# A change to a kernel

A Trainium2 kernel in Tile for eight cores. Each change is traced through the code before it is run; then its result is given, and at the end why.

## The inputs

From the reference program:

~~~python
kernel_name = 'mk_recurrent_d1_jaxref_r4_57ef6a'
~~~

The reference program's inputs, by name, type and shape, before any split over the cores:

~~~text
L0_attn_x: bfloat16 [4, 1024, 256]
L0_attn_Wq: bfloat16 [256, 1024]
L0_attn_bq: bfloat16 [1024]
L0_attn_Wkv: bfloat16 [256, 256]
L0_attn_bkv: bfloat16 [256]
L0_attn_Wo: bfloat16 [1024, 256]
L0_ffn_router_w: bfloat16 [256, 8]
L0_ffn_router_b: bfloat16 [8]
L0_ffn_w1: bfloat16 [8, 256, 1024]
L0_ffn_b1: bfloat16 [8, 1024]
L0_ffn_w2: bfloat16 [8, 1024, 256]
L0_ffn_b2: bfloat16 [8, 256]
~~~

## The kernel

This version passes the check below.

~~~python
import math
import ml_dtypes
import numpy as np
import concourse.bass as bass
import concourse.tile as tile
from concourse import libnrt, mybir
dt = mybir.dt
AF = mybir.ActivationFunctionType
ALU = mybir.AluOpType
AX = mybir.AxisListType
BF, F16, F32, I32, U32 = dt.bfloat16, dt.float16, dt.float32, dt.int32, dt.uint32
T, D, H, HD, E, FF = 1024, 256, 8, 128, 8, 1024
NB = T // 128
CAP = 512
SCALE = 1.0 / math.sqrt(HD)
NEG = -1.0e30
def input_shard_spec():
    return {"L0_attn_x": (("core_a", "core_b"), None, None)}
def _tables():
    pos = np.arange(T, dtype=np.float32)[:, None]
    inv = np.exp(-math.log(10000.0) * np.arange(0, HD, 2, dtype=np.float32) / HD).astype(np.float32)
    ang = pos * inv[None, :]
    pe = np.zeros((T, HD), np.float32)
    pe[:, 0::2] = np.sin(ang)
    pe[:, 1::2] = np.cos(ang)
    blk = pe.reshape(NB, 64, 2, HD).transpose(0, 2, 1, 3)
    pe_k = np.ascontiguousarray(blk.reshape(T, HD).T).astype(np.float16)
    pe_q = np.stack([np.ascontiguousarray(blk[:, h].reshape(512, HD).T) for h in range(2)]).astype(np.float16)
    r = np.arange(64)
    ktok = (2 * r[None, :] + np.arange(2)[:, None]).reshape(128)
    mask = np.zeros((2, 128, 192), np.float32)
    for h in range(2):
        m = np.where(ktok[None, :] > (2 * r + h)[:, None], NEG, 0.0)
        mask[h, :, 0:128] = np.concatenate([m, m])
        mask[h, :, 128:192] = m.T
    return pe_k, pe_q, mask.astype(ml_dtypes.bfloat16)
def kernel(tc, ins, outs):
    nc = tc.nc
    out = outs[0]
    x = ins["L0_attn_x"]
    pid = nc.partition_id()
    half = pid % 2
    pe_k_np, pe_q_np, mask_np = _tables()
    pe_k_d = nc.inline_tensor(pe_k_np, name="pe_k_table")
    pe_q_d = nc.inline_tensor(pe_q_np, name="pe_q_table")
    mask_d = nc.inline_tensor(mask_np, name="mask_table")
    with (
        tc.sbuf_pool(name="const", bufs=1) as cp,
        tc.sbuf_pool(name="work", bufs=2) as wp,
        tc.tile_pool(name="dr", bufs=1, space=bass.MemoryType.DRAM) as dp,
        tc.psum_pool(name="ps_v", bufs=3) as ps_v,
        tc.psum_pool(name="ps_t", bufs=1) as ps_t,
    ):
        V = nc.vector
        ps_s_cm = tc.psum_pool(name="ps_s", bufs=2)
        ps_s = ps_s_cm.__enter__()
        xk = cp.tile([128, NB, D], BF, name="xk", tag="ba")
        xv = x[0].rearrange("(g j r s) d -> g s r j d", g=2, r=64, s=2)
        for g in (1, 0):
            for s in range(2):
                eng = nc.sync if s == 0 else nc.scalar
                eng.dma_start(out=xk[64 * s:64 * s + 64, 4 * g:4 * g + 4, :], in_=xv[g, s])
        vec = cp.tile([128, 128], BF, name="vec")
        V.memset(vec[:], 0.0)
        wact = cp.tile([128, 1], F32, name="wact")
        V.memset(wact[:], 0.0)
        nc.scalar.activation(wact[:], wact[:], AF.Exp)
        wkv = cp.tile([128, 2, 256], BF, name="wkv")
        nc.sync.dma_start(out=wkv[:], in_=ins["L0_attn_Wkv"][:, :].rearrange("(k p) n -> p k n", p=128))
        wq = cp.tile([128, 2, 1024], BF, name="wq", tag="bb")
        nc.sync.dma_start(out=wq[:], in_=ins["L0_attn_Wq"][:, :].rearrange("(k p) n -> p k n", p=128))
        nc.scalar.dma_start(out=vec[0:8, :], in_=ins["L0_attn_bq"][:].rearrange("(a b) -> a b", b=128))
        nc.scalar.dma_start(out=vec[8:10, :], in_=ins["L0_attn_bkv"][:].rearrange("(a b) -> a b", b=128))
        nc.scalar.dma_start(out=vec[10:74, :], in_=ins["L0_ffn_b1"][:, :].rearrange("e (a b) -> (e a) b", b=128))
        nc.scalar.dma_start(out=vec[74:90, :], in_=ins["L0_ffn_b2"][:, :].rearrange("e (a b) -> (e a) b", b=128))
        peq = cp.tile([128, 512], F16, name="peq")
        nc.sync.dma_start(out=peq[:], in_=pe_q_d[bass.ds(half, 1)].rearrange("s p n -> (s p) n"))
        pek = cp.tile([128, T], F16, name="pek")
        nc.sync.dma_start(out=pek[:], in_=pe_k_d[:, :])
        xo = cp.tile([128, 4, D], BF, name="xo")
        nc.sync.dma_start(out=xo[:], in_=x[0].rearrange("(t p s) d -> s p t d", p=128, s=2)[bass.ds(half, 1)].rearrange("s p t d -> (s p) t d"))
        maskb = cp.tile([128, 192], BF, name="maskb")
        nc.sync.dma_start(out=maskb[:], in_=mask_d[bass.ds(half, 1)].rearrange("s p n -> (s p) n"))
        rw = cp.tile([128, 2, E], BF, name="rw")
        nc.sync.dma_start(out=rw[:], in_=ins["L0_ffn_router_w"][:, :].rearrange("(k p) e -> p k e", p=128))
        bvb = cp.tile([128, HD], BF, name="bvb")
        nc.sync.dma_start(out=bvb[:], in_=ins["L0_attn_bkv"][HD:2 * HD].partition_broadcast(128))
        rb = cp.tile([128, E], BF, name="rb")
        nc.sync.dma_start(out=rb[:], in_=ins["L0_ffn_router_b"][:].partition_broadcast(128))
        wo = cp.tile([128, H, D], BF, name="wo")
        w1 = cp.tile([128, E, 2, FF], BF, name="w1")
        w2 = cp.tile([128, E, 8, D], BF, name="w2")
        nc.sync.dma_start(out=wo[:], in_=ins["L0_attn_Wo"][:, :].rearrange("(h p) n -> p h n", p=128))
        for e in range(E):
            nc.sync.dma_start(out=w1[:, e], in_=ins["L0_ffn_w1"][e].rearrange("(k p) n -> p k n", p=128))
            nc.sync.dma_start(out=w2[:, e], in_=ins["L0_ffn_w2"][e].rearrange("(c p) n -> p c n", p=128))
        warm = cp.tile([128, 512], BF, name="warm")
        V.memset(warm[:], 0.0)
        wps0 = ps_t.tile([128, 512], F32, name="wps0", tag="pt")
        for i in range(26):
            nc.tensor.matmul(wps0[:], lhsT=warm[:, 0:128], rhs=warm[:], start=True, stop=True)
        mhalf = cp.tile([128, 12], F32, name="mhalf")
        nc.gpsimd.memset(mhalf[:], -0.5)
        id16 = cp.tile([128, 128], F16, name="id16")
        nc.gpsimd.memset(id16[:], 1.0)
        nc.gpsimd.affine_select(out=id16[:], in_=id16[:], pattern=[[-1, 128]], compare_op=ALU.is_equal, fill=0.0, base=0, channel_multiplier=1)
        idb = cp.tile([128, 128], BF, name="idb")
        V.tensor_copy(out=idb[:], in_=id16[:])
        mv = cp.tile([128, 12, 2], F32, name="mv")
        rstd = cp.tile([128, 12], F32, name="rstd")
        xn = cp.tile([128, NB, D], F16, name="xn", tag="bc")
        xno = cp.tile([128, 4, D], BF, name="xno")
        def ln_stats(src, base):
            for j in range(4):
                st = wp.tile([128, 6], F32, name="st", bufs=4)
                V.bn_stats(out=st[:], in_=src[:, j, :])
                V.bn_aggr(out=mv[:, base + j, :], in_=st[:])
            ve = wp.tile([128, 4], F32, name="ve")
            V.tensor_scalar(out=ve[:], in0=mv[:, base:base + 4, 1], scalar1=1e-5, scalar2=None, op0=ALU.add)
            nc.gpsimd.tensor_tensor(out=rstd[:, base:base + 4], in0=ve[:], in1=mhalf[:, base:base + 4], op=ALU.pow)
        def ln_apply(src, dst, base):
            for j in range(4):
                V.tensor_scalar(out=dst[:, j, :], in0=src[:, j, :], scalar1=mv[:, base + j, 0:1], scalar2=rstd[:, base + j:base + j + 1], op0=ALU.subtract, op1=ALU.mult)
        for g in (1, 0):
            ln_stats(xk[:, 4 * g:4 * g + 4, :], 4 * g)
        xnT = cp.tile([128, 2, T], F16, name="xnT", tag="bd")
        kT = cp.tile([128, T], F16, name="kT")
        v = cp.tile([128, NB, HD + 1], BF, name="v")
        nc.gpsimd.memset(v[:, :, HD:HD + 1], 1.0)
        vps = ps_v.tile([128, 128], BF, name="vps", tag="pv")
        nc.tensor.transpose(vps[:], vec[:], idb[:])
        vt = cp.tile([128, 128], F32, name="vt")
        ones = cp.tile([128, 128], BF, name="ones")
        nc.gpsimd.memset(ones[:], 1.0)
        maskT = cp.tile([128, H, 64], BF, name="maskT")
        nc.gpsimd.tensor_copy(out=maskT[:], in_=maskb[:, 128:192].unsqueeze(1).to_broadcast([128, H, 64]))
        q16 = cp.tile([128, NB, H, 64], F16, name="q16")
        h64 = half * 64
        def kproj(g):
            kp = ps_v.tile([128, 512], F32, name="kp", tag="pv")
            for k in range(2):
                nc.tensor.matmul(kp[:], lhsT=wkv[:, k, 0:128], rhs=xnT[:, k, 512 * g:512 * g + 512], start=(k == 0), stop=(k == 1))
            V.scalar_tensor_tensor(out=kT[:, 512 * g:512 * g + 512], in0=kp[:], scalar=vt[:, 8:9], in1=pek[:, 512 * g:512 * g + 512], op0=ALU.add, op1=ALU.add)
        def qproj(g, mode):
            for h2 in range(4):
                if mode == "pe":
                    qp = ps_s.tile([128, 2, 512], F32, name="qp", tag="sp")
                else:
                    qp = ps_v.tile([128, 2, 256], F32, name="qp", tag="pv")
                for a in range(2):
                    hd = 2 * h2 + a
                    act = mode == "pe" and a == 1
                    qv = qp[:, a, 0:256].rearrange("p (m c) -> p m c", c=64)
                    for k in range(2):
                        nc.tensor.matmul(qv, lhsT=wq[:, k, 128 * hd:128 * hd + 128], rhs=xnT[:, k, 512 * g:512 * g + 512].rearrange("p (m c) -> p m c", c=128)[:, :, bass.ds(h64, 64)], start=(k == 0), stop=(k == 1 and not act))
                    if act:
                        nc.tensor.matmul(qp[:, a, 0:256], lhsT=id16[:], rhs=peq[:, 256 * g:256 * g + 256], start=False, stop=True)
                        nc.scalar.activation(q16[:, 4 * g:4 * g + 4, hd, :], qv, AF.Identity, bias=vt[:, hd:hd + 1])
                    else:
                        V.scalar_tensor_tensor(out=q16[:, 4 * g:4 * g + 4, hd, :], in0=qv, scalar=vt[:, hd:hd + 1], in1=peq[:, 256 * g:256 * g + 256].rearrange("p (m c) -> p m c", c=64), op0=ALU.add, op1=ALU.add)
        def vproj(g):
            vp = ps_v.tile([128, 4, 128], F32, name="vp", tag="pv")
            for j in range(4):
                for k in range(2):
                    nc.tensor.matmul(vp[:, j, :], lhsT=xnT[:, k, 512 * g + 128 * j:512 * g + 128 * j + 128], rhs=wkv[:, k, 128:256], start=(k == 0), stop=(k == 1))
            V.tensor_tensor(out=v[:, 4 * g:4 * g + 4, 0:HD], in0=vp[:], in1=bvb[:].unsqueeze(1).to_broadcast([128, 4, HD]), op=ALU.add)
        for g in (1, 0):
            ln_apply(xk[:, 4 * g:4 * g + 4, :], xn[:, 4 * g:4 * g + 4, :], 4 * g)
            tp = ps_v.tile([128, 2, 512], F16, name="tp", tag="pv")
            for j in range(4):
                for k in range(2):
                    nc.tensor.transpose(tp[:, k, 128 * j:128 * j + 128], xn[:, 4 * g + j, 128 * k:128 * k + 128], id16[:])
            if g == 1:
                V.tensor_copy(out=vt[:], in_=vps[:])
            for k in range(2):
                eng = V.tensor_copy if k == 0 else nc.scalar.copy
                eng(xnT[:, k, 512 * g:512 * g + 512], tp[:, k, :])
            if g == 1:
                qproj(1, "pe")
        kproj(0)
        kproj(1)
        aT = cp.tile([128, 4, H, 128], BF, name="aT")
        s_sb = cp.tile([128, 4, D], BF, name="s_sb")
        rcall = cp.tile([128, 7, 4], F32, name="rcall")
        negc = cp.tile([128, 1], F32, name="negc")
        steps = []
        for m in range(NB - 1, 0, -1):
            js = list(range(m + 1))
            for i in range(0, m + 1, 2):
                steps.append((m, js[i:i + 2]))
        sidx = {m: [i for i, st_ in enumerate(steps) if st_[0] == m] for m in range(1, NB)}
        pts, pvs = {}, {}
        def scores(i):
            m, js = steps[i]
            sp = ps_s.tile([128, 2, 512], F32, name="sp")
            qv = q16[:, m, :, :].rearrange("p a c -> p (a c)")
            for a, j in enumerate(js):
                nc.tensor.matmul(sp[:, a, :], lhsT=kT[:, 128 * j:128 * j + 128], rhs=qv, start=True, stop=(j != m))
                if j == m:
                    nc.tensor.matmul(sp[:, a, :], lhsT=idb[:], rhs=maskT[:].rearrange("p a c -> p (a c)"), start=False, stop=True)
            if i == 0:
                cm = cp.tile([128, 1], BF, name="cm")
                V.tensor_reduce(out=cm[:], in_=sp[:, 0, :], op=ALU.max, axis=AX.X)
                cps = ps_t.tile([128, 1], F32, name="cps", tag="pt")
                nc.tensor.matmul(cps[:], lhsT=ones[:], rhs=cm[:], start=True, stop=True)
                V.tensor_scalar(out=negc[:], in0=cps[:], scalar1=-1.06 * SCALE / 128.0, scalar2=None, op0=ALU.mult)
            if js[0] == 0:
                pts[m] = wp.tile([128, NB, 512], BF, name="pt", tag="hh")
            n = len(js)
            nc.scalar.activation(pts[m][:, js[0]:js[0] + n, :], sp[:, 0:n, :], AF.Exp, bias=negc[:, 0:1], scale=SCALE)
        def values(m, u):
            p = u // 2
            if u % 2 == 0:
                pvs[m, p] = ps_v.tile([128, 2, HD + 1], F32, name=f"pv{p}", tag="pv")
            pv = pvs[m, p]
            for j in range(m + 1):
                nc.tensor.matmul(pv[:, u % 2, :], lhsT=pts[m][:, j, 128 * u:128 * u + 128], rhs=v[:, j, :], start=(j == 0), stop=(j == m))
            if u % 2 == 1:
                rc = rcall[:, m - 1, 2 * p:2 * p + 2]
                V.reciprocal(out=rc, in_=pv[:, :, HD])
                an = wp.tile([128, 2, HD], BF, name=f"an{p}", bufs=2)
                V.tensor_tensor(out=an[:], in0=pv[:, :, 0:HD], in1=rc.unsqueeze(2).to_broadcast([128, 2, HD]), op=ALU.mult)
                ans.setdefault(m, []).append(an)
        ans = {}
        def flush(m):
            tp = ps_t.tile([128, 4, 128], BF, name="atp", tag="pt")
            for u in range(4):
                nc.tensor.transpose(tp[:, u, :], ans[m][u // 2][:, u % 2, :], idb[:])
            t, q = m // 2, m % 2
            V.tensor_copy(out=aT[:, t, :, 64 * q:64 * q + 64], in_=tp[:].rearrange("p u (h c) -> p (u h) c", h=2))
        def exact_unit(m, hp, pT):
            n = 128 * (m + 1)
            sp = ps_s.tile([128, T], F32, name="spx", tag="sp")
            lhsT = q16[:, m, 2 * hp:2 * hp + 2, :].rearrange("p a c -> p (a c)")
            for c0 in range(0, n, 512):
                w = min(512, n - c0)
                nc.tensor.matmul(sp[:, c0:c0 + w], lhsT=lhsT, rhs=kT[:, c0:c0 + w], start=True, stop=(c0 + w != n))
            nc.tensor.matmul(sp[:, n - 128:n], lhsT=idb[:], rhs=maskb[:, 0:128], start=False, stop=True)
            nm = wp.tile([128, 1], F32, name="nm", bufs=4)
            V.tensor_reduce(out=nm[:], in_=sp[:, 0:n], op=ALU.max, axis=AX.X, negate=True)
            V.tensor_scalar(out=nm[:], in0=nm[:], scalar1=SCALE, scalar2=None, op0=ALU.mult)
            w = 1024 if m else 128
            pr = wp.tile([128, w], F16, name=f"pr{w}", tag="a1" if m else "pr", bufs=1 if m else 4)
            sm = wp.tile([128, 1], F32, name="sm", bufs=4)
            nc.scalar.activation(pr[:, 0:n], sp[:, 0:n], AF.Exp, bias=nm[:, 0:1], scale=SCALE, accum_out=sm[:])
            rc = wp.tile([128, 1], F32, name="rc", bufs=4)
            V.reciprocal(out=rc[:], in_=sm[:])
            V.tensor_scalar(out=pr[:, 0:n], in0=pr[:, 0:n], scalar1=rc[:, 0:1], scalar2=None, op0=ALU.mult)
            return pr
        def exact_t(m, hp, pr, pT):
            tp = ps_t.tile([128, NB, 128], F16, name="ptp", tag="pt")
            for j in range(m + 1):
                nc.tensor.transpose(tp[:, j, :], pr[:, 128 * j:128 * j + 128], id16[:])
            V.tensor_copy(out=pT[:, 0:m + 1, 128 * hp:128 * hp + 128], in_=tp[:, 0:m + 1, :])
        def exact_v(m, pT):
            ap_ = ps_v.tile([128, H, 64], F32, name="ap_", tag="pv")
            for j in range(m + 1):
                nc.tensor.matmul(ap_[:].rearrange("p h c -> p (h c)"), lhsT=v[:, j, 0:HD], rhs=pT[:, j, :], start=(j == 0), stop=(j == m))
            t, q = m // 2, m % 2
            V.tensor_copy(out=aT[:, t, :, 64 * q:64 * q + 64], in_=ap_[:])
        def attn_exact(m):
            pT = cp.tile([128, NB, 512], F16, name="pT", tag="ct")
            for hp in range(4):
                exact_t(m, hp, exact_unit(m, hp, pT), pT)
            exact_v(m, pT)
        S4 = [128, 4, E]
        R = {}
        def router_a():
            R["tri"] = tri = cp.tile([128, 128], BF, name="tri")
            nc.gpsimd.affine_select(out=tri[:], in_=ones[:], pattern=[[1, 128]], compare_op=ALU.is_gt, fill=0.0, base=0, channel_multiplier=-1)
            R["io8"] = io8 = cp.tile([128, E], F32, name="io8")
            nc.gpsimd.iota(io8[:], pattern=[[1, E]], base=0, channel_multiplier=0, allow_small_or_imprecise_dtypes=True)
            R["iot"] = iot = cp.tile([128, T], F16, name="iot")
            nc.gpsimd.iota(iot[:], pattern=[[1, T]], base=0, channel_multiplier=0, allow_small_or_imprecise_dtypes=True)
            ln_stats(xo[:], 8)
            op_ = ps_v.tile([128, 2, 512], BF, name="op_", tag="pv")
            for t in range(4):
                for k in range(2):
                    nc.tensor.transpose(op_[:, k, 128 * t:128 * t + 128], xo[:, t, 128 * k:128 * k + 128], idb[:])
            xoT = cp.tile([128, 2, 512], BF, name="xoT", tag="fin")
            V.tensor_copy(out=xoT[:], in_=op_[:])
            rp = ps_v.tile([128, 5, E], F32, name="rp", tag="pv")
            for k in range(2):
                nc.tensor.matmul(rp[:, 4, :], lhsT=ones[:], rhs=rw[:, k, :], start=(k == 0), stop=(k == 1))
            for t in range(4):
                for k in range(2):
                    nc.tensor.matmul(rp[:, t, :], lhsT=xoT[:, k, 128 * t:128 * t + 128], rhs=rw[:, k, :], start=(k == 0), stop=(k == 1))
            rs_ = cp.tile([128, 5, E], F32, name="rs_")
            V.tensor_copy(out=rs_[:], in_=rp[:])
            lg = cp.tile(S4, F32, name="lg")
            tmp = cp.tile(S4, F32, name="tmp")
            V.tensor_tensor(out=tmp[:], in0=rs_[:, 4:5, :].to_broadcast(S4), in1=mv[:, 8:12, 0:1].to_broadcast(S4), op=ALU.mult)
            V.tensor_tensor(out=lg[:], in0=rs_[:, 0:4, :], in1=tmp[:], op=ALU.subtract)
            V.tensor_tensor(out=lg[:], in0=lg[:], in1=rstd[:, 8:12].unsqueeze(2).to_broadcast(S4), op=ALU.mult)
            V.tensor_tensor(out=lg[:], in0=lg[:], in1=rb[:].unsqueeze(1).to_broadcast(S4), op=ALU.add)
            R["mx"] = mx = cp.tile([128, 4, 8], F32, name="mx")
            ix = cp.tile([128, 4, 8], U32, name="ix")
            for t in range(4):
                V.max(out=mx[:, t, :], in_=lg[:, t, :])
                V.max_index(out=ix[:, t, :], in_max=mx[:, t, :], in_values=lg[:, t, :])
            ixf = cp.tile([128, 4, 2], F32, name="ixf")
            V.tensor_copy(out=ixf[:], in_=ix[:, :, 0:2])
            R["oh"] = oh = [cp.tile(S4, F32, name=f"oh{i}") for i in range(2)]
            for i in range(2):
                V.tensor_tensor(out=oh[i][:], in0=io8[:].unsqueeze(1).to_broadcast(S4), in1=ixf[:, :, i:i + 1].to_broadcast(S4), op=ALU.is_equal)
            R["keep"] = keep = cp.tile(S4, BF, name="keep")
            V.tensor_tensor(out=keep[:], in0=oh[0][:], in1=oh[1][:], op=ALU.add)
            ln_apply(xo[:], xno[:], 8)
        def router_b():
            keep, oh, tri = R["keep"], R["oh"], R["tri"]
            cpz = ps_v.tile([128, 5, E], F32, name="cpz", tag="pv")
            for t in range(4):
                for u in range(t):
                    nc.tensor.matmul(cpz[:, t, :], lhsT=ones[:], rhs=keep[:, u, :], start=(u == 0), stop=False)
                nc.tensor.matmul(cpz[:, t, :], lhsT=tri[:], rhs=keep[:, t, :], start=(t == 0), stop=True)
            for t in range(4):
                nc.tensor.matmul(cpz[:, 4, :], lhsT=ones[:], rhs=keep[:, t, :], start=(t == 0), stop=(t == 3))
            sc = [cp.tile([128, 16], F32, name=f"sc{i}") for i in range(4)]
            for i in range(4):
                nc.gpsimd.memset(sc[i][:], 0.0)
            V.tensor_copy(out=sc[0][:, 8:16], in_=cpz[:, 4, :])
            for i in range(3):
                V.tensor_tensor(out=sc[i + 1][:, 8:16], in0=sc[i][:, 8:16], in1=sc[i][:, 8 - (1 << i):16 - (1 << i)], op=ALU.add)
            R["ni"] = ni = cp.tile([128, 16], I32, name="ni")
            base = sc[3][:, 7:15]
            pos = cp.tile(S4, F32, name="pos")
            V.tensor_tensor(out=pos[:], in0=cpz[:, 0:4, :], in1=base.unsqueeze(1).to_broadcast(S4), op=ALU.add)
            R["pf"], R["si"] = [], []
            for i in range(2):
                V.tensor_tensor(out=oh[i][:], in0=oh[i][:], in1=pos[:], op=ALU.mult)
                pf = cp.tile([128, 4], F32, name=f"pf{i}")
                V.tensor_reduce(out=pf[:], in_=oh[i][:], op=ALU.add, axis=AX.X)
                si = cp.tile([128, 4], U32, name=f"si{i}")
                V.tensor_copy(out=si[:], in_=pf[:])
                R["pf"].append(pf)
                R["si"].append(si)
            sent = []
            for t in range(4):
                for i in range(2):
                    d = nc.gpsimd.indirect_dma_start(out=xdr[:, :], out_offset=bass.IndirectOffsetOnAxis(ap=R["si"][i][:, t:t + 1], axis=0), in_=xno[:, t, :], in_offset=None)
                    for p in sent:
                        tc.declare_no_dep(d.ins, p.ins, reason="the slots of all scatters are distinct rows")
                    sent.append(d)
            for i in range(2):
                nc.gpsimd.memset(yTe[i][:], 0.0)
            nc.gpsimd.memset(xsT[:, :, T:], 0.0)
            V.tensor_scalar(out=ni[:, 0:8], in0=sc[0][:, 8:16], scalar1=1.0, scalar2=None, op0=ALU.max)
            V.tensor_copy(out=ni[:, 8:16], in_=base)
            R["xg"] = xg = cp.tile([128, 8, D], BF, name="xg", tag="ba")
            rd = nc.sync.dma_start(out=xg[:], in_=xdr[:, :].rearrange("(c p) d -> p c d", p=128))
            for p in sent:
                tc.add_manual_dep(rd.ins, p.ins.name, mybir.DependencyInfo(mybir.DependencyClass.Sync, mybir.DependencyReason.DATA), reason="reads the rows of every scatter")
            mx = R["mx"]
            gd = cp.tile([128, 4], F32, name="gd")
            V.tensor_tensor(out=gd[:], in0=mx[:, :, 1], in1=mx[:, :, 0], op=ALU.subtract)
            ge = cp.tile([128, 4], F32, name="ge")
            nc.scalar.activation(ge[:], gd[:], AF.Exp)
            R["g"] = g = [cp.tile([128, 4], F32, name=f"g{i}") for i in range(2)]
            V.tensor_scalar(out=g[0][:], in0=ge[:], scalar1=1.0, scalar2=None, op0=ALU.add)
            V.reciprocal(out=g[0][:], in_=g[0][:])
            V.tensor_tensor(out=g[1][:], in0=g[0][:], in1=ge[:], op=ALU.mult)
        ct = cp.tile([128, 4, T], F16, name="ct", tag="ct")
        cs = cp.tile([128, 8, 4, 128], F16, name="cs")
        def gate_rows(t):
            a1 = wp.tile([128, T], F16, name="a1", bufs=1)
            V.tensor_scalar(out=ct[:, t, :], in0=R["iot"][:], scalar1=R["pf"][0][:, t:t + 1], scalar2=R["g"][0][:, t:t + 1], op0=ALU.is_equal, op1=ALU.mult)
            V.tensor_scalar(out=a1[:], in0=R["iot"][:], scalar1=R["pf"][1][:, t:t + 1], scalar2=R["g"][1][:, t:t + 1], op0=ALU.is_equal, op1=ALU.mult)
            V.tensor_tensor(out=ct[:, t, :], in0=ct[:, t, :], in1=a1[:], op=ALU.add)
        def gate_cols(i):
            tp = ps_v.tile([128, 2, 4, 128], F16, name="ctp", tag="pv")
            for a in range(2):
                for t in range(4):
                    nc.tensor.transpose(tp[:, a, t, :], ct[:, t, 256 * i + 128 * a:256 * i + 128 * a + 128], id16[:])
            V.tensor_copy(out=cs[:, 2 * i:2 * i + 2], in_=tp[:])
        xsT = cp.tile([128, 2, T + CAP], BF, name="xsT")
        yT = cp.tile([128, 2, T + CAP], BF, name="yT")
        def dispatch(i):
            tp = ps_v.tile([128, 2, 512], BF, name="xtp", tag="pv")
            for k in range(2):
                for c in range(4):
                    nc.tensor.transpose(tp[:, k, 128 * c:128 * c + 128], R["xg"][:, 4 * i + c, 128 * k:128 * k + 128], idb[:])
            for k in range(2):
                eng = V.tensor_copy if k == 0 else nc.scalar.copy
                eng(xsT[:, k, 512 * i:512 * i + 512], tp[:, k, :])
        engs = {"pe": nc.tensor, "act": nc.scalar, "dve": nc.vector}
        ET = {"pe": mybir.EngineType.PE, "act": mybir.EngineType.Activation, "dve": mybir.EngineType.DVE}
        regs, bases = {}, {}
        def load_counts():
            why = "counts are clamped to at least 1 and at most 512 tokens route to one expert"
            _, cv = nc.values_load_multi_w_load_instructions(R["ni"][0:1, 0:8], engines=list(ET.values()), min_val=1, max_val=CAP, skip_runtime_bounds_check_because=why)
            _, bv = nc.values_load_multi_w_load_instructions(R["ni"][0:1, 8:16], engines=list(ET.values()) + [mybir.EngineType.Pool], min_val=0, max_val=T, skip_runtime_bounds_check_because="prefix sums of the counts, which add up to 1024")
            for nm, eng in engs.items():
                for e0 in (0, 4):
                    rr_ = [eng.shape_register(e0 + i) for i in range(4)]
                    eng.move_shape(rr_, [[(1, cv[e0 + i])] for i in range(4)])
                    for i in range(4):
                        regs[nm, e0 + i] = rr_[i]
            for e in range(E):
                bases[e] = bv[e]
        def dyn(ap, nm, e):
            return ap.shape_from_register(regs[nm, e])
        hhs, xss, P = {}, {}, {}
        yTe = [cp.tile([128, 2, CAP], BF, name=f"yTe{i}") for i in range(2)]
        def up(e, c2):
            if c2 == 0:
                hhs[e] = wp.tile([128, 8, CAP], BF, name="hh", tag="hh")
                xss[e] = wp.tile([128, 2, CAP], BF, name="xs", bufs=3)
                eng = nc.gpsimd if e > 1 else V
                eng.tensor_copy(out=xss[e][:], in_=xsT[:, :, bass.ds(bases[e], CAP)])
            hh = hhs[e]
            for a in range(2):
                c = 2 * c2 + a
                hp = P["h"].tile([128, CAP], F32, name="hp", tag="hp")
                for k in range(2):
                    nc.tensor.matmul(dyn(hp[:], "pe", e), lhsT=w1[:, e, k, 128 * c:128 * c + 128], rhs=dyn(xss[e][:, k, :], "pe", e), start=(k == 0), stop=(k == 1))
                b = vt[:, 10 + 8 * e + c:11 + 8 * e + c]
                if a == 0:
                    nc.scalar.activation(dyn(hh[:, c, :], "act", e), dyn(hp[:], "act", e), AF.Relu, bias=b)
                else:
                    V.tensor_scalar(out=dyn(hh[:, c, :], "dve", e), in0=dyn(hp[:], "dve", e), scalar1=b, scalar2=0.0, op0=ALU.add, op1=ALU.max)
        yps = {}
        def down(e, k, hf):
            if hf == 0:
                yps[e, k] = ps_v.tile([128, CAP], F32, name="yp", tag="pv")
            yp = yps[e, k]
            for c in range(4 * hf, 4 * hf + 4):
                nc.tensor.matmul(dyn(yp[:], "pe", e), lhsT=w2[:, e, c, 128 * k:128 * k + 128], rhs=dyn(hhs[e][:, c, :], "pe", e), start=(c == 0), stop=(c == 7))
            if hf == 1:
                b = vt[:, 74 + 2 * e + k:75 + 2 * e + k]
                if k == 0:
                    nc.scalar.activation(dyn(yTe[e % 2][:, k, :], "act", e), dyn(yp[:], "act", e), AF.Identity, bias=b)
                else:
                    V.tensor_scalar(out=dyn(yTe[e % 2][:, k, :], "dve", e), in0=dyn(yp[:], "dve", e), scalar1=b, scalar2=None, op0=ALU.add)
                    V.tensor_copy(out=yT[:, :, bass.ds(bases[e], CAP)], in_=yTe[e % 2][:])
        xdr = dp.tile([T, D], BF, name="xdr")
        for i in sidx[7]:
            scores(i)
            if i == 1:
                vproj(0)
                router_a()
            if i == 2:
                qproj(0, "dve")
                vproj(1)
        prs = {}
        pT0 = cp.tile([128, 1, 512], F16, name="pT0")
        for m in range(NB - 1, 0, -1):
            nxt = list(sidx[m - 1]) if m > 1 else []
            for u in range(4):
                if nxt and (u == 0 or len(nxt) >= 4 - u):
                    scores(nxt.pop(0))
                values(m, u)
                if u == 1 and m + 1 in ans:
                    flush(m + 1)
                if m == 7 and u == 0:
                    router_b()
                if m == 6:
                    gate_rows(u)
                if m == 5:
                    prs[u] = exact_unit(0, u, None)
                if m == 4:
                    exact_t(0, u, prs[u], pT0)
                if m == 3:
                    gate_cols(u)
            if m == 4:
                exact_v(0, pT0)
            for i in nxt:
                scores(i)
        flush(1)
        rr = cp.tile([128, 2], F32, name="rr")
        rcv = rcall[:].rearrange("p m u -> p (m u)")
        V.tensor_reduce(out=rr[:, 0:1], in_=rcv, op=ALU.min, axis=AX.X)
        V.tensor_reduce(out=rr[:, 1:2], in_=rcv, op=ALU.max, axis=AX.X)
        okt = cp.tile([128, 2], F32, name="okt")
        V.tensor_scalar(out=okt[:, 0:1], in0=rr[:, 0:1], scalar1=1e-35, scalar2=None, op0=ALU.is_ge)
        V.tensor_scalar(out=okt[:, 1:2], in0=rr[:, 1:2], scalar1=1e25, scalar2=None, op0=ALU.is_le)
        okb = cp.tile([128, 1], BF, name="okb")
        V.tensor_tensor(out=okb[:], in0=okt[:, 0:1], in1=okt[:, 1:2], op=ALU.mult)
        okp = ps_t.tile([128, 1], F32, name="okp", tag="pt")
        nc.tensor.matmul(okp[:], lhsT=ones[:], rhs=okb[:], start=True, stop=True)
        bad = cp.tile([128, 1], I32, name="bad")
        V.tensor_scalar(out=bad[:], in0=okp[:], scalar1=127.5, scalar2=None, op0=ALU.is_lt)
        def proj(t):
            wps = ps_v.tile([128, D], F32, name="wps", tag="pv")
            for hd in range(H):
                nc.tensor.matmul(wps[:], lhsT=aT[:, t, hd, :], rhs=wo[:, hd, :], start=(hd == 0), stop=(hd == H - 1))
            nc.scalar.mul(s_sb[:, t, :], wps[:], 0.5)
        flag = nc.values_load(bad[0:1, 0:1], min_val=0, max_val=1)
        with tc.If(flag > 0):
            for m in range(NB - 1, 0, -1):
                attn_exact(m)
        recv = [cp.tile([128, 8, D], BF, name=f"recv{t}", tag="b"+"abcd"[t]) for t in range(4)]
        for r in recv:
            nc.gpsimd.memset(r[:], 0.0)
        ps_s_cm.__exit__(None, None, None)
        ps_h_cm = tc.psum_pool(name="ps_h", bufs=4)
        P["h"] = ps_h_cm.__enter__()
        load_counts()
        dispatch(0)
        dispatch(1)
        for c2 in range(4):
            up(0, c2)
        for e in range(E):
            for c2 in range(4):
                if e + 1 < E:
                    up(e + 1, c2)
                down(e, c2 // 2, c2 % 2)
            if e < 4:
                proj(3 - e)
        yr = cp.tile([128, 8, D], BF, name="yr")
        for i in range(4):
            tp = ps_v.tile([128, 2, D], BF, name="ytp", tag="pv")
            for a in range(2):
                for k in range(2):
                    nc.tensor.transpose(tp[:, a, 128 * k:128 * k + 128], yT[:, k, 256 * i + 128 * a:256 * i + 128 * a + 128], idb[:])
            if i % 2 == 0:
                V.tensor_copy(out=yr[:, 2 * i:2 * i + 2, :], in_=tp[:])
            else:
                nc.scalar.copy(yr[:, 2 * i:2 * i + 2, :], tp[:])
        fin = cp.tile([128, 4, D], BF, name="fin", tag="fin")
        ov = out[:, :, :].rearrange("b (t p s) d -> t p b (s d)", t=4, s=2)
        for t in (3, 2, 1, 0):
            o2 = P["h"].tile([128, D], F32, name="o2", tag="hp")
            o = o2[:]
            for c in range(8):
                nc.tensor.matmul(o, lhsT=cs[:, c, t, :], rhs=yr[:, c, :], start=(c == 0), stop=(c == 7))
            th = wp.tile([128, D], F32, name="th")
            nc.scalar.activation(th[:], o, AF.Tanh, scale=0.5)
            u = wp.tile([128, D], F32, name="u")
            V.scalar_tensor_tensor(out=u[:], in0=th[:], scalar=1.0, in1=o, op0=ALU.add, op1=ALU.mult)
            V.tensor_tensor(out=u[:], in0=u[:], in1=s_sb[:, t, :], op=ALU.mult)
            V.tensor_tensor(out=fin[:, t, :], in0=u[:], in1=xo[:, t, :], op=ALU.add)
        with tc.collective(replica_groups=[list(range(8))], shared_outs=[r[:] for r in recv], sems=4) as cc:
            for arm in tc.SwitchCoreId([mybir.EngineType.Pool], n=256):
                rank = arm.logical % 8
                phys = [libnrt.logical_to_physical_core_id(arm.logical - rank + r, arm.node_id_4, trn_type="TRN2") for r in range(8)]
                masks = [libnrt.get_dma_mask_from_physical(p, phys[0]) for p in phys]
                root = libnrt.PhysicalAddress.from_phys(phys[0])
                for t in (3, 2, 1, 0):
                    cc.remote_dma(recv[t][:, rank, :], fin[:, t, :], remote_sem=cc.sems[t], pid=root.pnc, routing_id=root.rid, dma_engine_mask=masks[rank])
                if rank == 0:
                    for t in (3, 2, 1, 0):
                        cc.wait_inc(cc.sems[t], sum(m.bit_count() for m in masks), acquire=[recv[t][:]])
        for t in (3, 2, 1, 0):
            nc.sync.dma_start(out=ov[t], in_=recv[t][:].rearrange("p (b s) d -> p b (s d)", s=2))
        ps_h_cm.__exit__(None, None, None)
~~~

## The check

Each version is built for the chip and then run in the instruction-level simulator with its race detector on. The run must end, and the outputs must be finite and agree with the reference within bounds. A version can fail by a data race, a semaphore race, a deadlock, NaN or inf, wrong values, a read of memory that it has not written, or a refusal by the build. The simulator fills memory that was never written with NaN and refuses most reads of bytes that still belong to an earlier tile. Tile gives a tile its slot at its first write; tiles of one tag take their slots in the order in which the code first writes them, while other ready work may be reordered; a deadlock over slots is found when the kernel is built.

## Change 1, to the kernel above

~~~diff
--- before.py
+++ after.py
@@ -258,8 +258,34 @@
                 nc.tensor.matmul(ap_[:].rearrange("p h c -> p (h c)"), lhsT=v[:, j, 0:HD], rhs=pT[:, j, :], start=(j == 0), stop=(j == m))
             t, q = m // 2, m % 2
             V.tensor_copy(out=aT[:, t, :, 64 * q:64 * q + 64], in_=ap_[:])
+        FB = {}
+        def first_block(stage):
+            if stage == 0:
+                sp = ps_v.tile([128, 4, 128], F32, name="sp0", tag="pv")
+                for u in range(4):
+                    nc.tensor.matmul(sp[:, u, :], lhsT=q16[:, 0, 2 * u:2 * u + 2, :].rearrange("p a c -> p (a c)"), rhs=kT[:, 0:128], start=True, stop=False)
+                    nc.tensor.matmul(sp[:, u, :], lhsT=idb[:], rhs=maskb[:, 0:128], start=False, stop=True)
+                nm = cp.tile([128, 4], F32, name="nm0")
+                V.tensor_reduce(out=nm[:], in_=sp[:], op=ALU.max, axis=AX.X, negate=True)
+                V.tensor_scalar(out=nm[:], in0=nm[:], scalar1=SCALE, scalar2=None, op0=ALU.mult)
+                pr = FB["pr"] = cp.tile([128, 4, 128], F16, name="pr0")
+                sm = FB["sm"] = cp.tile([128, 4], F32, name="sm0")
+                for u in range(4):
+                    nc.scalar.activation(pr[:, u, :], sp[:, u, :], AF.Exp, bias=nm[:, u:u + 1], scale=SCALE, accum_out=sm[:, u:u + 1])
+            elif stage == 1:
+                pr, sm = FB["pr"], FB["sm"]
+                rc = cp.tile([128, 4], F32, name="rc0")
+                V.reciprocal(out=rc[:], in_=sm[:])
+                V.tensor_tensor(out=pr[:], in0=pr[:], in1=rc[:].unsqueeze(2).to_broadcast([128, 4, 128]), op=ALU.mult)
+            elif stage == 2:
+                tp = ps_v.tile([128, 4, 128], F16, name="ptp0", tag="pv")
+                for u in range(4):
+                    nc.tensor.transpose(tp[:, u, :], FB["pr"][:, u, :], id16[:])
+                V.tensor_copy(out=pT0[:, 0, :], in_=tp[:].rearrange("p u c -> p (u c)"))
+            else:
+                exact_v(0, pT0)
         def attn_exact(m):
-            pT = cp.tile([128, NB, 512], F16, name="pT", tag="ct")
+            pT = cp.tile([128, NB, 512], F16, name="pT", tag="cs")
             for hp in range(4):
                 exact_t(m, hp, exact_unit(m, hp, pT), pT)
             exact_v(m, pT)
@@ -360,13 +386,16 @@
             V.reciprocal(out=g[0][:], in_=g[0][:])
             V.tensor_tensor(out=g[1][:], in0=g[0][:], in1=ge[:], op=ALU.mult)
         ct = cp.tile([128, 4, T], F16, name="ct", tag="ct")
-        cs = cp.tile([128, 8, 4, 128], F16, name="cs")
+        CS = {}
         def gate_rows(t):
             a1 = wp.tile([128, T], F16, name="a1", bufs=1)
             V.tensor_scalar(out=ct[:, t, :], in0=R["iot"][:], scalar1=R["pf"][0][:, t:t + 1], scalar2=R["g"][0][:, t:t + 1], op0=ALU.is_equal, op1=ALU.mult)
             V.tensor_scalar(out=a1[:], in0=R["iot"][:], scalar1=R["pf"][1][:, t:t + 1], scalar2=R["g"][1][:, t:t + 1], op0=ALU.is_equal, op1=ALU.mult)
             V.tensor_tensor(out=ct[:, t, :], in0=ct[:, t, :], in1=a1[:], op=ALU.add)
         def gate_cols(i):
+            if i == 0:
+                CS["cs"] = cp.tile([128, 8, 4, 128], F16, name="cs", tag="cs")
+            cs = CS["cs"]
             tp = ps_v.tile([128, 2, 4, 128], F16, name="ctp", tag="pv")
             for a in range(2):
                 for t in range(4):
@@ -441,7 +470,6 @@
             if i == 2:
                 qproj(0, "dve")
                 vproj(1)
-        prs = {}
         pT0 = cp.tile([128, 1, 512], F16, name="pT0")
         for m in range(NB - 1, 0, -1):
             nxt = list(sidx[m - 1]) if m > 1 else []
@@ -453,16 +481,12 @@
                     flush(m + 1)
                 if m == 7 and u == 0:
                     router_b()
-                if m == 6:
+                if m == 6 and u < 2:
+                    first_block(u)
+                if m == 5 and u < 2:
+                    first_block(2 + u)
+                if m == 3:
                     gate_rows(u)
-                if m == 5:
-                    prs[u] = exact_unit(0, u, None)
-                if m == 4:
-                    exact_t(0, u, prs[u], pT0)
-                if m == 3:
-                    gate_cols(u)
-            if m == 4:
-                exact_v(0, pT0)
             for i in nxt:
                 scores(i)
         flush(1)
@@ -485,18 +509,18 @@
                 nc.tensor.matmul(wps[:], lhsT=aT[:, t, hd, :], rhs=wo[:, hd, :], start=(hd == 0), stop=(hd == H - 1))
             nc.scalar.mul(s_sb[:, t, :], wps[:], 0.5)
         flag = nc.values_load(bad[0:1, 0:1], min_val=0, max_val=1)
-        with tc.If(flag > 0):
+        with tc.If(flag > 0, preferred_fallthrough_block=False):
             for m in range(NB - 1, 0, -1):
                 attn_exact(m)
-        recv = [cp.tile([128, 8, D], BF, name=f"recv{t}", tag="b"+"abcd"[t]) for t in range(4)]
-        for r in recv:
-            nc.gpsimd.memset(r[:], 0.0)
         ps_s_cm.__exit__(None, None, None)
         ps_h_cm = tc.psum_pool(name="ps_h", bufs=4)
         P["h"] = ps_h_cm.__enter__()
         load_counts()
         dispatch(0)
         dispatch(1)
+        recv = [cp.tile([128, 8, D], BF, name=f"recv{t}", tag="b"+"abcd"[t]) for t in range(4)]
+        for r in recv:
+            nc.gpsimd.memset(r[:], 0.0)
         for c2 in range(4):
             up(0, c2)
         for e in range(E):
@@ -506,6 +530,8 @@
                 down(e, c2 // 2, c2 % 2)
             if e < 4:
                 proj(3 - e)
+            else:
+                gate_cols(e - 4)
         yr = cp.tile([128, 8, D], BF, name="yr")
         for i in range(4):
             tp = ps_v.tile([128, 2, D], BF, name="ytp", tag="pv")
@@ -522,7 +548,7 @@
             o2 = P["h"].tile([128, D], F32, name="o2", tag="hp")
             o = o2[:]
             for c in range(8):
-                nc.tensor.matmul(o, lhsT=cs[:, c, t, :], rhs=yr[:, c, :], start=(c == 0), stop=(c == 7))
+                nc.tensor.matmul(o, lhsT=CS["cs"][:, c, t, :], rhs=yr[:, c, :], start=(c == 0), stop=(c == 7))
             th = wp.tile([128, D], F32, name="th")
             nc.scalar.activation(th[:], o, AF.Tanh, scale=0.5)
             u = wp.tile([128, D], F32, name="u")
~~~

### Trace

1. The diff, hunk by hunk.
- `first_block(stage)` is new. It uses two `ps_v` tiles of tag "pv" (`sp0`, `ptp0`), four `cp` tiles (`nm0`, `pr0`, `sm0`, `rc0`) and `pT0`, and it calls `exact_v(0, pT0)`.
- `pT` in `attn_exact` moves from tag "ct" to tag "cs".
- `cs` is now created inside `gate_cols(0)` with tag "cs" and kept in `CS`.
- `prs` and the three calls for block 0 (`exact_unit`, `exact_t`, `exact_v`) are dropped. `first_block` 0 and 1 run at m=6, 2 and 3 at m=5, and `gate_rows` moves from m=6 to m=3.
- The `If` gets `preferred_fallthrough_block=False`.
- `recv` and its memsets move below `dispatch(1)`.
- `gate_cols(e - 4)` runs after experts 4 to 7, and the last matmul reads `CS["cs"]`.

2. Stage 0, operands. For u=0 the stationary operand is `q16[:, 0, 0:2, :]`, [128, 128], and the moving operand is `kT[:, 0:128]`; for u=3 it is heads 6 and 7. The output is (2 heads × 64 rows) by 128 keys. The old `exact_unit(0, hp)` had the same lhsT, n=128 and w=128, and the same mask matmul `lhsT=idb[:], rhs=maskb[:, 0:128]`. Who writes `q16[:, 0]`? `qproj(0, "dve")` writes `q16[:, 0:4, hd, :]` at i=2 of the m=7 scores, before m=6 in code. `kT` is complete after `kproj(1)`. Both are written under those names before the first read.

3. Stage 0, bits of the bank. `sp0` is 4·128·4 = 2048 bytes, one bank. Each u issues start=True on its 128 columns and then start=False on the same columns. The Trainium skill's PSUM page says a `first_mm` matmul clears the bits of the whole bank in its quadrants. Does u=1's start spoil u=0? Group 0 has both matmuls issued before group 1 starts, and the skill's TensorE page says matmuls start and complete in program order. The clear removes bits, not data, and no later matmul touches group 0. All inputs (`idb`, `maskb`, `kT`, `q16`) are whole tiles produced earlier, so nothing makes the second matmul of a group depend on the next group. The groups stay closed one by one.

4. Stage 0, softmax. `V.tensor_reduce` on [128, 4, 128] over X with negate gives [128, 4], which fits `nm0`; it is fp32 and a max, so no low-precision sum arises. One tensor input is in PSUM, which VectorE may read. The four activations write `pr[:, u, :]` and `accum_out=sm[:, u:u + 1]`, columns 0 to 3, each once. With bias −max·SCALE, every exponent is at most 0 and the sum at least about 1, so the reciprocal is finite. `sm0` has all four columns written before stage 1 reads it.

5. Stage 1. `rc[:].unsqueeze(2).to_broadcast([128, 4, 128])` multiplies row block u by its own reciprocal, the old per-unit scaling. Both SBUF inputs start at partition 0, so the quadrant hazard does not arise. `pr` is rewritten in place, element on element; Tile orders it behind the activations and ahead of the transposes.

6. Stages 2 and 3. `ptp0` is F16, as are `pr0` and `id16`, and a transpose writes the input dtype. Four 128-column slices, unit step and even length, fill 1024 bytes. The copy flattens "p u c -> p (u c)" to 512 columns; the old `exact_t` put unit hp at `128 * hp`, the same place. `exact_v(0, pT0)` then writes `aT[:, 0, :, 0:64]` from `v[:, 0]`, and `flush(1)` writes columns 64 to 127. `pT0` is bound before the m loop, so the closure finds it. Closed by `pT0 = cp.tile([128, 1, 512], F16, name="pT0")`.

7. Slots of "pv", three of one bank. At m=6, u=0, `values(6, 0)` opens pv0, then `sp0` takes a second slot, and pv0 finishes at u=1 with its multiply. pv1 opens at u=2. At m=5, u=0: pv0 is open and `ptp0` is second; at u=1 pv0 ends inside `values`, then `ap_` follows. Can a tile wait on one that waits on it? No more than two are open at once in code, and each new tile's readers need nothing from a later "pv" tile. No cycle forms.

8. Tag "cs". `pT` is 8·512·2 = 8192 bytes and `cs` is 8·4·128·2 = 8192 bytes. In code order the seven `pT` tiles of the `If` come first, then `cs` at e=4. Inside the `If`, `pT(m)` is last read by `exact_v(m)`, before `pT(m-1)` is first written. Could `cs` have been first written before the `If` and so hold the slot that `pT` needs? Its creation is under `if i == 0:` in `gate_cols`, first called after expert 4. It is written as `cs[:, 2 * i:2 * i + 2]` for i=0..3, covering 0 to 7, before the final matmuls read c=0..7. The "pv" tag also spans the `If` (`ap_` inside, `xtp` after), so a tag used across the block is handled by the same release mechanism.

9. Tag "ct". `ct` must now survive the `If`, since its readers run at e=4 to 7. If `pT` still used "ct", the exact path would wait for a release that comes later. The line `name="pT", tag="cs"` prevents that. `ct[:, t, :]` is written for t=0..3 at m=3, u=0..3, all before the `If`. Its inputs `R["iot"]`, `R["pf"]` and `R["g"]` come from `router_a` and `router_b` at m=7.

10. Tag "a1", one slot. `gate_rows` uses it at m=3, and `pr` inside the `If` uses it afterwards. The fourth `a1` is read by its add in the same call, so it is released before the `If`. The tag "pr" (4 × 256 bytes) vanishes and `pr0` adds 1024, so SBUF grows only by three four-column fp32 tiles. No sum is needed.

11. `recv`. Tag "ba" holds `xk`, `xg`, then recv0. `xg`'s last readers are the transposes of `dispatch(1)`, now ahead of the memset in code too. "bb", "bc" and "bd" had their last readers (`qproj`, the transposes of `xn`, `vproj`) at or before m=7. The memsets on Pool precede `up(2)`'s Pool copy and need nothing from it. Does the collective see them? `shared_outs=[r[:] for r in recv]` still follows the memsets by seven experts of code, and Tile tracks those writes.

12. `gate_cols` in the expert loop. After e=4 the "pv" order is yp(4,0), yp(4,1), `ctp`, yp(5,0). `ctp` is 2·4·128·2 = 2048 bytes, one bank, read by a single VectorE copy. Earlier passes through the loop put `wps` of `proj` in that place. `ps_s` has closed by then, but `ctp` is in `ps_v`. For e=7, `gate_cols(3)` reads ct columns 768 to 1023. No wait runs back to it.

13. Names and the keyword. No remaining line uses bare `cs` outside `gate_cols`, nor `prs`. The definition behind `preferred_fallthrough_block` is left out; the block has no `Else`, and the name speaks of layout rather than condition, so `flag > 0` still guards the exact path.

14. Weighing. No printed line leads to a race, an unwritten read or a slot cycle. The riskiest new access is `cs` in the slot of `pT` while `ct` stays live over the `If`; the separate tags and the first write of `cs` in `gate_cols`, after the `If` in code, close it. The residual doubt is the unseen keyword. The forecast is that the version passes.

Verdict before the run: it passes the check (chance of passing: 88 in 100).

### Result

The version passed the check.

## Why change 1 passed

A near version deadlocked:

~~~text
concourse.bass_interp.DeadlockException: Deadlock detected!
Tile recv0_1543 (needed by I-1547, InstMemset from kernel.py::514) is waiting for a slot of tag 'ba' of pool 'const' (bufs=1); all of that tag's slots are held by xg_562.
Tile pT_939 (needed by I-938, BassTileConditionalBlock from kernel.py::509) is waiting for a slot of tag 'ct' of pool 'const' (bufs=1); all of that tag's slots are held by ct_327.
If the tiles on a line above must be live at the same time, raise bufs= for their tag or give some of them another tag.
[cut]
~~~

From that version to this one:

~~~diff
--- before.py
+++ after.py
@@ -286,5 +286,5 @@
                 exact_v(0, pT0)
         def attn_exact(m):
-            pT = cp.tile([128, NB, 512], F16, name="pT", tag="ct")
+            pT = cp.tile([128, NB, 512], F16, name="pT", tag="cs")
             for hp in range(4):
                 exact_t(m, hp, exact_unit(m, hp, pT), pT)
@@ -387,5 +387,5 @@
             V.tensor_tensor(out=g[1][:], in0=g[0][:], in1=ge[:], op=ALU.mult)
         ct = cp.tile([128, 4, T], F16, name="ct", tag="ct")
-        cs = cp.tile([128, 8, 4, 128], F16, name="cs")
+        CS = {}
         def gate_rows(t):
             a1 = wp.tile([128, T], F16, name="a1", bufs=1)
@@ -394,4 +394,7 @@
             V.tensor_tensor(out=ct[:, t, :], in0=ct[:, t, :], in1=a1[:], op=ALU.add)
         def gate_cols(i):
+            if i == 0:
+                CS["cs"] = cp.tile([128, 8, 4, 128], F16, name="cs", tag="cs")
+            cs = CS["cs"]
             tp = ps_v.tile([128, 2, 4, 128], F16, name="ctp", tag="pv")
             for a in range(2):
@@ -510,7 +513,4 @@
             for m in range(NB - 1, 0, -1):
                 attn_exact(m)
-        recv = [cp.tile([128, 8, D], BF, name=f"recv{t}", tag="b"+"abcd"[t]) for t in range(4)]
-        for r in recv:
-            nc.gpsimd.memset(r[:], 0.0)
         ps_s_cm.__exit__(None, None, None)
         ps_h_cm = tc.psum_pool(name="ps_h", bufs=4)
@@ -519,4 +519,7 @@
         dispatch(0)
         dispatch(1)
+        recv = [cp.tile([128, 8, D], BF, name=f"recv{t}", tag="b"+"abcd"[t]) for t in range(4)]
+        for r in recv:
+            nc.gpsimd.memset(r[:], 0.0)
         for c2 in range(4):
             up(0, c2)
@@ -546,5 +549,5 @@
             o = o2[:]
             for c in range(8):
-                nc.tensor.matmul(o, lhsT=cs[:, c, t, :], rhs=yr[:, c, :], start=(c == 0), stop=(c == 7))
+                nc.tensor.matmul(o, lhsT=CS["cs"][:, c, t, :], rhs=yr[:, c, :], start=(c == 0), stop=(c == 7))
             th = wp.tile([128, D], F32, name="th")
             nc.scalar.activation(th[:], o, AF.Tanh, scale=0.5)
~~~

The version moves the last read of `ct` past the `If`: `gate_cols(e - 4)` runs after experts 4 to 7. The place where that could break is the single slot of tag "ct". In the near version `pT` still had `tag="ct"`, and the build reported `pT_939`, needed by the conditional block, waiting for tag 'ct' held by `ct_327`. `ct` frees that slot only after the transposes in `gate_cols`, which the code places after the `If` and whose "pv" tiles come behind the block's `ap_` in the order of their tag, so the block and the holder's readers waited on each other. Here `tag="cs"` on `pT` takes it out of that queue. `cs`, whose first write comes after the block, shares the slot behind the last `pT`.

The message's other line has `recv0_1543` waiting for 'ba', held by `xg_562`. `xg` is last read by `dispatch(1)`. In the near version the `recv` memsets stood before that call; here they stand after it. The same order passed in the starting kernel, where `gate_cols` finished at m=3, before the `If`. So the 'ba' line is likely a consequence of the stuck block. That `tag="cs"` alone would have sufficed is not run.

The message gives the one slot of the tag (`bufs=1`) and the tile that holds it; that a tile is released only after all its accesses is Tile's rule.

On a chip. No chip run of this version is shown, and a pass in the simulator leaves that open.

The trace in hindsight. The forecast was right. Step 9 decided it: it says the exact path "would wait for a release that comes later" if `pT` kept "ct", which is the near version's message. Step 8 closes the new sharing, and its 8192 bytes for `pT` and for `cs` recount correctly. Step 11 gives the right order for `xg` and `recv`. Steps 3 and 6 recount as 2048 and 1024 bytes.

One count in step 11 is false: the collective follows the `recv` memsets by all eight experts of the loop, `for e in range(E):`, not seven; its conclusion does not change. Step 13 rested on the unseen definition of `preferred_fallthrough_block`; the result settles that the build accepts it. The pass also settles the doubt about `cs` following `pT` across the block.

To carry over. When the last reader of a tile written before a conditional block is moved past the block, check whether a tile written inside that block shares its single-slot tag; the block then waits for a release that only later code can give, and if that code has to come behind the block (here through the order of tag "pv"), the two wait on each other.
